# A change to a kernel

A Trainium2 kernel in Tile for eight cores. Each change is traced through the code before it is run; then its result is given, and at the end why.

## The inputs

From the reference program:

~~~python
kernel_name = 'mk_adj_ffn_d1_adj_r2_b4f3a0'
_drawn_inputs = setup_float32
def setup_float32(seed: int=0):
    np.random.seed(seed)
    _w = jnp.asarray
    def _rec_inputs():
        import jax
        import jax.numpy as jnp
        _gk = jax.random.key(0)
        x = -0.0002928 + 1 * jax.random.normal(jax.random.fold_in(_gk, 1), (3327, 256), jnp.float32)
        _a = jax.random.bernoulli(jax.random.fold_in(_gk, 2), 0.00480914, (3327, 3327))
        _af = _a.astype(jnp.float32)
        adj = _af
        return (x, adj)
    x, adj = _rec_inputs()
    def _L0_gnn_setup():
        import jax, jax.numpy as jnp
        import numpy as np
        N = 4096
        D_IN = 256
        HEADS = 8
        DPH = 256 // HEADS
        EDGE_P = 0.01
        key = jax.random.key(0)
        k1, k2, k3 = jax.random.split(key, 3)
        H = jax.random.normal(k1, (N, D_IN), dtype=jnp.float32)
        adj = (jax.random.uniform(k2, (N, N)) < EDGE_P).astype(jnp.float32)
        limit = float(np.sqrt(6.0 / (D_IN + DPH)))
        W = jax.random.uniform(k3, (HEADS, D_IN, DPH), jnp.float32, -limit, limit)
        b = jnp.zeros((HEADS, DPH), jnp.float32)
        return {'H': H, 'adj': adj, 'W': W, 'b': b}
    _L0_gnn_all = _L0_gnn_setup()
    _L0_gnn_in = {k: v for k, v in _L0_gnn_all.items() if k in ('W', 'b')}
    del _L0_gnn_all
    def _L0_ffn_setup():
        import jax, jax.numpy as jnp
        import numpy as np
        B, S, D, H, E = (4, 512, 256, 1024, 8)
        key = jax.random.key(0)
        ks = jax.random.split(key, 7)
        scale = 1.0 / np.sqrt(D)
        return {'x': jax.random.normal(ks[0], (B, S, D), dtype=jnp.float32), 'Wg': jax.random.normal(ks[1], (D, E), dtype=jnp.float32) * scale, 'bg': jnp.zeros((E,), dtype=jnp.float32), 'W1': jax.random.normal(ks[2], (E, D, H), dtype=jnp.float32) * scale, 'b1': jnp.zeros((E, H), dtype=jnp.float32), 'W2': jax.random.normal(ks[3], (E, H, D), dtype=jnp.float32) * (1.0 / np.sqrt(H)), 'b2': jnp.zeros((E, D), dtype=jnp.float32)}
    _L0_ffn_all = _L0_ffn_setup()
    _L0_ffn_in = {k: v for k, v in _L0_ffn_all.items() if k in ('Wg', 'bg', 'W1', 'b1', 'W2', 'b2')}
    del _L0_ffn_all
    return {'x': x, 'adj': adj, 'L0_gnn_W': _L0_gnn_in['W'], 'L0_gnn_b': _L0_gnn_in['b'], 'L0_ffn_Wg': _L0_ffn_in['Wg'], 'L0_ffn_bg': _L0_ffn_in['bg'], 'L0_ffn_W1': _L0_ffn_in['W1'], 'L0_ffn_b1': _L0_ffn_in['b1'], 'L0_ffn_W2': _L0_ffn_in['W2'], 'L0_ffn_b2': _L0_ffn_in['b2']}
def setup_float32(seed=0):
    import zlib
    import numpy as np
    out = dict(_drawn_inputs(seed))
    spreads = {'L0_gnn_b': (0.0, 0.403),
     'L0_ffn_bg': (0.0, 0.721),
     'L0_ffn_b1': (0.0, 0.8),
     'L0_ffn_b2': (0.0, 0.8)}
    factors = {}
    for name, (base, spread) in spreads.items():
        noise = np.random.default_rng([zlib.crc32(name.encode()), seed]).standard_normal(out[name].shape)
        drawn = base * np.exp(spread * noise) if base else spread * noise
        out[name] = jnp.asarray(drawn.astype(out[name].dtype))
    for name, factor in factors.items():
        out[name] = (out[name] * factor).astype(out[name].dtype)
    return out
def setup_inputs():
    return {k: jnp.asarray(v).astype(jnp.bfloat16) for k, v in setup_float32(0).items()}
~~~

## The kernel

This version passes the check below. Parts that the changes do not touch are left out, as marked.

~~~python
import numpy as np
import ml_dtypes
import concourse.bass as bass
import concourse.tile as tile
from concourse import mybir
from concourse.libnrt import PhysicalAddress, get_dma_mask_from_physical, logical_to_physical_core_id
F32, BF16, F16, I32 = mybir.dt.float32, mybir.dt.bfloat16, mybir.dt.float16, mybir.dt.int32
ALU = mybir.AluOpType
ACTF = mybir.ActivationFunctionType
AX = mybir.AxisListType
ET = mybir.EngineType
N, D, E, H = 3327, 256, 8, 1024
TP, NT = 104, 4
R = TP * NT
NC = 26
# ... lines 16 to 24 stand in the diff
def row_start(r):
    return r * (N - R) // 7
# ... lines 27 to 49 stand in the diff
    V, S, G, PE = nc.vector, nc.scalar, nc.gpsimd, nc.tensor
    out = outs[0]
    x, adj = ins["x"], ins["adj"]
    cb, cf = _consts()
    cb_d = nc.inline_tensor(cb, name="cb")
    cf_d = nc.inline_tensor(cf, name="cf")
    with (
        tc.sbuf_pool(name="const", bufs=1) as cp,
        tc.sbuf_pool(name="big", bufs=1) as bp,
        tc.sbuf_pool(name="work", bufs=3) as wp,
        tc.psum_pool(name="pp", bufs=1) as pp,
        tc.manual_schedule(),
    ):
        cbf = cp.tile([128, cb.shape[1]], BF16, name="cbf")
        ident = cbf[:, 0:128]
# ... lines 65 to 72 stand in the diff
            return 128 * c - (c >= 4)
        def load_x(c0, c1, eng=S):
            lo = chunk_row(c0)
            eng.dma_start(xr[:, c0:c1, :], x[lo:lo + (c1 - c0) * 128, :].rearrange("(c p) d -> p c d", p=128))
        def load_adj(c0, c1):
            lo = chunk_row(c0)
            nc.sync.dma_start_transpose(at[:, c0:c1, :], adj[bass.ds(start, R), lo:lo + (c1 - c0) * 128])
        xl = bp.tile([TP + 1, NT, D], BF16, name="xl")
        gw = cp.tile([128, 2, 8, 32], BF16, name="gw")
# ... lines 82 to 88 stand in the diff
        G.dma_start(br[80:82, :], ins["L0_gnn_b"][:, :].rearrange("h e -> (h e)").rearrange("(c p) -> c p", p=128))
# ... lines 90 to 103 stand in the diff
        S.preload_act_table_set("natural_log_exp_and_others")
        pid = nc.sync.partition_id()
        start = nc.sync.snap((pid * (N - R)) // 7, min_val=0, max_val=N - R)
        load_adj(*GROUPS[0])
        load_adj(*GROUPS[1])
        nc.sync.dma_start(cbf[:], cb_d[:, :])
        load_x(*GROUPS[3], nc.sync)
        load_gw(0)
        load_gw(1)
        load_adj(*GROUPS[2])
        nc.sync.dma_start(xl[0:TP, :, :], x[bass.ds(start, R), :].rearrange("(t p) d -> p t d", t=NT))
# ... lines 115 to 137 stand in the diff
        zt = bp.tile([128, 2, R], BF16, name="zt")
        epst = cp.tile([128, 1], F32, name="epst")
        G.memset(epst[:], EPS)
# ... lines 141 to 143 left out
        x2 = [pp.tile([TP, 2, D], F32, name=f"x2{i}") for i in range(2)]
        def misc(shape, dtype, name):
            return pp.tile(shape, dtype, name=name, tag="misc")
        wps = misc([128, 512], F32, "wps")
        for _ in range(15):
# ... lines 149 to 155 left out
        def stats(g, prev):
            c0, c1 = GROUPS[g]
            n = c1 - c0
            st = wp.tile([128, n, 6], F32, name="st", tag="st")
            mv = wp.tile([128, n, 2], F32, name="mv", tag="mv")
            for i in range(n):
# ... lines 162 to 169 stand in the diff
            rstd = rstd_of(mv[:, :, 1], n, 128, "rstd")
            nmr = wp.tile([128, n], F32, name="nmr", tag="nmr")
            return mv, rstd, nmr
        def minus(mv, rstd, nmr):
            V.scalar_tensor_tensor(nmr[:], mv[:, :, 0], -1.0, rstd[:], op0=ALU.mult, op1=ALU.mult)
        def norm(g, sts):
            mv, rstd, nmr = sts
            c0, c1 = GROUPS[g]
            for c in range(c0, c1):
                i = c - c0
                m = NE[g][i]
                if m == "A":
                    S.activation(xn[:, c, :], xr[:, c, :], ACTF.Identity,
                                 bias=nmr[:, i:i + 1], scale=rstd[:, i:i + 1])
                else:
                    (V if m == "V" else G).tensor_scalar(
                        xn[:, c, :], xr[:, c, :], mv[:, i, 0:1], rstd[:, i:i + 1],
                        op0=ALU.subtract, op1=ALU.mult)
# ... lines 188 to 194 stand in the diff
        with (
            tc.psum_pool(name="ptr", bufs=2) as ptr,
            tc.psum_pool(name="pz", bufs=1) as pz,
        ):
            zps = [pz.tile([128, R], F32, name=f"zps{k}") for k in range(2)]
            def mac(c):
                for k in range(2):
                    PE.matmul(zps[k][:], lhsT=xn[:, c, k * 128:(k + 1) * 128], rhs=at[:, c, :],
# ... lines 203 to 207 left out
            def prep_a():
# ... lines 209 to 211 left out
                for a in range(2):
                    for k in range(2):
                        PE.transpose(pr["wtp"][:, a, k * 128:(k + 1) * 128], gwf[k][:, a * 128:(a + 1) * 128], ident)
            def prep_b():
                pb = pr["cm"]
                V.tensor_scalar(nbc[:, :, 0:8], pb[:, 0:64].rearrange("p (e c) -> p e c", c=8),
                                -1.0, None, op0=ALU.mult)
                V.tensor_scalar(nbc[:, :, 8:10], pb[:, 64:80].rearrange("p (e c) -> p e c", c=2),
                                -1.0, None, op0=ALU.mult)
# ... lines 221 to 226 stand in the diff
                    PE.matmul(pr["cm"][:], lhsT=onesd, rhs=wg[:, k, :], start=(k == 0), stop=(k == 1))
                pr["xl"] = ptr.tile([128, 2, R], BF16, name="xltp", tag="tr")
                for k in range(2):
                    for t in range(NT):
                        PE.transpose(pr["xl"][:, k, t * TP:(t + 1) * TP], xl[0:TP, t, k * 128:(k + 1) * 128],
# ... lines 232 to 251 left out
            def prep_x2():
                for i in range(2):
                    PE.matmul(x2[i][:].rearrange("p t d -> p (t d)"), lhsT=ident1,
                              rhs=xl[:, 2 * i:2 * i + 2, :].rearrange("p t d -> p (t d)"), start=True, stop=False)
            def prep_lg():
                lg = misc([TP, NT, 2, E], F32, "lg")
                PE.matmul(lg[:].rearrange("p t h e -> p (t h e)"), lhsT=ones[0:1, 0:TP], rhs=zrow,
                          start=True, stop=False)
                for t in range(NT):
                    for k in range(2):
# ... lines 262 to 267 stand in the diff
                if g < NG:
                    mv = stats(g, sts.get(g - 1))
                else:
                    minus(*sts[g - 1])
                if g >= 1:
                    norm(g - 1, sts.pop(g - 1))
# ... lines 274 to 284 stand in the diff
                if g == 2:
                    prep_a()
# ... lines 287 to 293 left out
            HR = R // 2
            for h in range(2):
# ... lines 296 to 302 stand in the diff
        PT = bp.tile([128, NQ, R], BF16, name="PT")
        slB = bp.tile([128, R], F16, name="slB")
        xs = bp.tile([128, NQ, 2, 128], BF16, name="xs")
        yb = bp.tile([128, NQ, D], BF16, name="yb")
        with (
            tc.psum_pool(name="ph", bufs=2) as ph,
            tc.psum_pool(name="p1", bufs=1) as p1,
        ):
            def misc2(shape, dtype, name):
                return p1.tile(shape, dtype, name=name, tag="yt")
# ... lines 313 to 318 left out
            for t in range(NT):
                for k in range(2):
                    PE.matmul(lg[:, t, :, :], lhsT=zt[:, k, t * TP:(t + 1) * TP], rhs=gh[:, :, k, :],
                              start=False, stop=(t == NT - 1 and k == 1))
            def dummies(n):
                d = ph.tile([128, 512], F32, name="dmy", tag="hp")
                for _ in range(n):
# ... lines 326 to 332 stand in the diff
            ls = cp.tile([TP, NT, E], F32, name="ls")
            V.tensor_copy(ls[:], lg[:, :, 0, :])
            for t in range(NT):
                V.bn_aggr(mv2[:, t, :], st2[:, t, :])
            V.tensor_tensor(ls[:], ls[:], lg[:, :, 1, :], op=ALU.add)
            rstd2 = rstd_of(mv2[:, :, 1], NT, TP, "rstd2")
# ... lines 339 to 345 stand in the diff
            def xn2_of(t):
                S.activation(xn2[:, t, :], x2[t // 2][:, t % 2, :], ACTF.Identity,
                             bias=nmr2[:, t:t + 1], scale=rstd2[:, t:t + 1])
            xn2_of(0)
            xn2_of(1)
            def bct(a, p=TP):
                return a.unsqueeze(2).broadcast_to([p, NT, E])
            oh = cp.tile([TP, NT, E], F32, name="oh")
            ohb = cp.tile([TP, NT, E], BF16, name="ohb")
            fi = cp.tile([TP, NT], F32, name="fi")
            V.tensor_tensor(oh[:], l[:], bct(mx[:]), op=ALU.is_equal)
            V.tensor_tensor(oh[:], oh[:], w8v, op=ALU.mult)
            V.tensor_reduce(fi[:], oh[:], axis=AX.X, op=ALU.max)
            V.tensor_tensor(ohb[:], w8v, bct(fi[:]), op=ALU.is_equal)
            PE.matmul(cnt[0:TP, 0, :], lhsT=tri, rhs=ohb[:].rearrange("p t e -> p (t e)"), start=False, stop=False)
            for t in range(NT - 1):
                PE.matmul(rk[:, t + 1:, :], lhsT=ones[0:TP, 0:TP],
# ... lines 363 to 372 stand in the diff
            xn2_of(2)
            xn2_of(3)
            se = cp.tile([TP, NT], F32, name="se")
            sc16 = cp.tile([TP, NT], F16, name="sc16")
            scs = cp.tile([128, NQ], F32, name="scs")
            rs = cp.tile([TP, NT, E], F32, name="rs")
            rr = cp.tile([TP, NT], F32, name="rr")
            V.tensor_tensor(rs[:], rk, ohb[:], op=ALU.mult)
            V.tensor_reduce(rr[:], rs[:], axis=AX.X, op=ALU.add)
            um = cp.tile([TP, NT], F32, name="um")
            slo = cp.tile([TP, NT], F32, name="slo")
            M = E * CAP
            def one_hots(lo, hi):
                for t in range(NT):
                    V.tensor_scalar(P[:, t, lo:hi], codes[0:TP, lo:hi], rr[:, t:t + 1], None, op0=ALU.is_equal)
            one_hots(0, 128)
            V.tensor_reduce(se[:], dl[:], axis=AX.X, op=ALU.add)
            with nc.allow_low_precision(reason="score in fp16"):
                V.reciprocal(sc16[:], se[:])
            ge = cp.tile([128, E, NOV], F32, name="ge")
# ... lines 393 to 448 stand in the diff
                for k, xp in enumerate((xpa, xpb)):
                    for t in range(NT):
                        PE.matmul(xp[:], lhsT=xn2[:, t, k * 128:(k + 1) * 128], rhs=P[:, t, 0:128],
                                  start=(t == 0), stop=(t == NT - 1))
                    (S.copy if k == 0 else V.tensor_copy)(xs[:, 0, k, :], xp[:])
                one_hots(128, 256)
                one_hots(256, M)
            def counts():
                for t in range(NT):
                    PE.matmul(cnt[:, 1, 0:E], lhsT=ones[0:TP, :], rhs=ohb[:, t, :], start=(t == 0), stop=(t == NT - 1))
            def scores(q, dst):
# ... lines 460 to 510 stand in the diff
                    for d in range(2):
# ... lines 512 to 517 stand in the diff
                                 bias=c1[:, d:d + 1])
            def back(q, quick=False):
                ysq = yss.pop(q)
                yt = p1.tile([128, D], BF16, name="yt", tag="yt")
                for d in range(2):
                    PE.transpose(yt[:, d * 128:(d + 1) * 128], ysq[:, d, :], ident)
                if quick:
                    S.activation(yb[:, q, 0:128], yt[:, 0:128], ACTF.Copy, scale=scs[:, q:q + 1])
# ... lines 526 to 594 stand in the diff
        with tc.collective(replica_groups=[list(range(8))], shared_outs=[every[:]], sems=8) as cc:
            for arm in tc.SwitchCoreId([ET.Pool, ET.SP], n=256):
                rank = arm.logical % 8
                phys = [logical_to_physical_core_id(arm.logical - rank + r, arm.node_id_4) for r in range(8)]
                masks = [get_dma_mask_from_physical(phys[r], phys[0]) for r in range(8)]
                if rank == 0:
# ... lines 601 to 609 stand in the diff
~~~

## The check

Each version is built for the chip and then run in the instruction-level simulator with its race detector on. The run must end, and the outputs must be finite and agree with the reference within bounds. A version can fail by a data race, a semaphore race, a deadlock, NaN or inf, wrong values, a read of memory that it has not written, or a refusal by the build. The simulator fills memory that was never written with NaN and refuses most reads of bytes that still belong to an earlier tile. Tile gives a tile its slot at its first write; tiles of one tag take their slots in the order in which the code first writes them, while other ready work may be reordered; a deadlock over slots is found when the kernel is built.

## Change 1, to the kernel above

~~~diff
--- before.py
+++ after.py
@@ -16,9 +16,11 @@
 GROUPS = [(c, min(c + 4, NC)) for c in range(0, NC, 4)]
 CAP = 64
 NOV = 6
-NB = E + NOV
-NQ = NB // 2
-SLOTS = NB * CAP
+EARLY = 5
+NJ = 2 * NOV
+NQ = 7
+NL = E // 2 + NOV
+SLOTS = NQ * 2 * CAP
 FAR = 4096.0
 CODE = 512
 EPS = 1e-5
@@ -27,23 +29,23 @@
 def input_shard_spec():
     return {}
 def _consts():
-    c = np.zeros((128, 128 + TP + 128 + 128 + 32 + TP), np.float32)
+    c = np.zeros((128, 128 + TP + 128 + 128 + TP), np.float32)
     c[:, :128] = np.eye(128)
     k, m = np.meshgrid(np.arange(TP), np.arange(TP), indexing="ij")
     c[:TP, 128:128 + TP] = (k < m)
     c[:, 128 + TP:256 + TP] = 1.0
     c[:, 256 + TP:384 + TP] = 1.0 / D
-    c[:, 384 + TP:416 + TP] = np.tile(CODE * np.arange(E) - 2048, NT)
-    c[:, 416 + TP:] = np.eye(128)[:, :TP]
-    c[TP, 416 + TP:] = 1.0
+    c[:, 384 + TP:] = np.eye(128)[:, :TP]
+    c[TP, 384 + TP:] = 1.0
     w8 = np.tile(8.0 - np.arange(E), NT)
-    jr = np.repeat(np.arange(NOV), E)
+    late = np.arange(E) >= EARLY
+    jr = (np.arange(NJ)[:, None] - NOV * late[None, :]).reshape(-1)
     thr = np.tile(np.arange(1, NOV + 1) * CAP, E)
-    ex = np.tile(np.arange(E), NOV)
-    k64 = CODE * np.arange(E) - 2048 - (FAR + CAP * (E - 1))
-    f = np.concatenate([w8, jr, thr, ex, np.ones(E), k64])
+    ex = (np.arange(E)[None, :] - EARLY * (np.arange(NJ) >= NOV)[:, None]).reshape(-1)
+    k64 = CODE * np.arange(E) - 2048 - (FAR + CAP * (E - 1)) - CAP * NOV * late
+    f = np.concatenate([w8, jr, thr, ex, np.arange(E) != EARLY, k64])
     f = np.broadcast_to(f, (128, f.size))
-    f = np.concatenate([f, np.arange(128)[:, None] + 128 * np.arange(NQ)[None, :]], axis=1)
+    f = np.concatenate([f, np.arange(128)[:, None] + 128 * np.arange(NL)[None, :]], axis=1)
     return c.astype(ml_dtypes.bfloat16), np.ascontiguousarray(f.astype(np.float32))
 def kernel(tc, ins, outs):
     nc = tc.nc
@@ -65,8 +67,7 @@
         tri = cbf[0:TP, 128:128 + TP]
         ones = cbf[:, 128 + TP:256 + TP]
         onesd = cbf[:, 256 + TP:384 + TP]
-        e64row = cbf[0:1, 384 + TP:416 + TP]
-        ident1 = cbf[0:TP + 1, 416 + TP:416 + 2 * TP]
+        ident1 = cbf[0:TP + 1, 384 + TP:384 + 2 * TP]
         xr = bp.tile([128, NC, D], BF16, name="xr")
         at = bp.tile([128, NC, R], BF16, name="at")
         def chunk_row(c):
@@ -82,7 +83,7 @@
         gwf = [gw[:, k, :, :].rearrange("p h e -> p (h e)") for k in range(2)]
         br = cp.tile([82, 128], BF16, name="br")
         wg = cp.tile([128, 2, E], BF16, name="wg")
-        bg = cp.tile([TP, E], BF16, name="bg")
+        bg = cp.tile([128, E], BF16, name="bg")
         cfs = cp.tile([128, cf.shape[1]], F32, name="cfs")
         G.dma_start(br[0:64, :], ins["L0_ffn_b1"][:, :].rearrange("e (c p) -> (e c) p", p=128))
         G.dma_start(br[64:80, :], ins["L0_ffn_b2"][:, :].rearrange("e (c p) -> (e c) p", p=128))
@@ -90,14 +91,18 @@
         G.dma_start(wg[:], ins["L0_ffn_Wg"][:, :].rearrange("(k p) e -> p k e", p=128))
         G.dma_start(xl[TP:TP + 1, :, :], ins["L0_gnn_b"][:, :].rearrange("h e -> (h e)").unsqueeze(0).unsqueeze(0)
                     .broadcast_to([1, NT, D]))
-        G.dma_start(bg[:], ins["L0_ffn_bg"][:].unsqueeze(0).broadcast_to([TP, E]))
+        G.dma_start(bg[:], ins["L0_ffn_bg"][:].unsqueeze(0).broadcast_to([128, E]))
         def load_gw(k):
             nc.sync.dma_start(gw[:, k, :, :], ins["L0_gnn_W"][:, k * 128:(k + 1) * 128, :].rearrange("h p e -> p h e"))
-        w1 = bp.tile([128, E, 2, H], BF16, name="w1")
-        w2 = bp.tile([128, E, 8, D], BF16, name="w2")
-        def load_w(e):
-            nc.sync.dma_start(w1[:, e, :, :], ins["L0_ffn_W1"][e].rearrange("(k p) h -> p k h", p=128))
-            nc.sync.dma_start(w2[:, e, :, :], ins["L0_ffn_W2"][e].rearrange("(c p) d -> p c d", p=128))
+        w1 = [bp.tile([128, n, 2, H], BF16, name=f"w1{i}") for i, n in enumerate((EARLY, E - EARLY))]
+        w2 = [bp.tile([128, n, 8, D], BF16, name=f"w2{i}") for i, n in enumerate((EARLY, E - EARLY))]
+        def at_place(w, p):
+            return w[p // EARLY][:, p % EARLY]
+        pmi = cp.tile([1, 1], I32, name="pmi")
+        def load_w(p, packed):
+            e = nc.sync.snap((packed // 8 ** (7 - p)) % 8, min_val=0, max_val=7)
+            nc.sync.dma_start(at_place(w1, p), ins["L0_ffn_W1"][bass.ds(e, 1)].rearrange("o (k p) h -> p (o k) h", p=128))
+            nc.sync.dma_start(at_place(w2, p), ins["L0_ffn_W2"][bass.ds(e, 1)].rearrange("o (c p) d -> p (o c) d", p=128))
         load_x(0, 2, nc.sync)
         load_x(2, 4)
         load_x(4, 12)
@@ -115,23 +120,25 @@
         load_x(*GROUPS[4], nc.sync)
         load_adj(*GROUPS[3])
         load_x(*GROUPS[5], nc.sync)
-        load_adj(*GROUPS[4])
-        load_x(*GROUPS[6], nc.sync)
-        load_adj(*GROUPS[5])
-        nc.sync.dma_start(cfs[:], cf_d[:, :])
-        load_adj(*GROUPS[6])
-        for e in range(E):
-            load_w(e)
+        def load_rest():
+            load_adj(*GROUPS[4])
+            load_x(*GROUPS[6], nc.sync)
+            load_adj(*GROUPS[5])
+            nc.sync.dma_start(cfs[:], cf_d[:, :])
+            packed = nc.values_load(pmi[0:1, 0:1], engines=(ET.SP,), min_val=0, max_val=8 ** 8 - 1)
+            load_adj(*GROUPS[6])
+            for p in range(E):
+                load_w(p, packed)
         codes = cp.tile([128, E * CAP], F16, name="codes")
-        iota = cp.tile([128, NOV * CAP], F16, name="iota")
+        iota = cp.tile([128, NJ * CAP], F16, name="iota")
         ident16 = cp.tile([TP, TP], F16, name="ident16")
         w8v = cfs[0:TP, 0:32].rearrange("p (t e) -> p t e", e=E)
-        jrs = cfs[:, 32:80].rearrange("p (j e) -> p j e", e=E)
-        thrs = cfs[:, 80:128].rearrange("p (e i) -> p e i", i=NOV)
-        exs = cfs[:, 128:176].rearrange("p (j e) -> p j e", e=E)
-        on8 = cfs[:, 176:184]
-        k64 = cfs[0:TP, 184:192]
-        iop = cfs[:, 192:192 + NQ]
+        jrs = cfs[:, 32:128].rearrange("p (j e) -> p j e", e=E)
+        thrs = cfs[:, 128:176].rearrange("p (e i) -> p e i", i=NOV)
+        exs = cfs[:, 176:272].rearrange("p (j e) -> p j e", e=E)
+        on8 = cfs[:, 272:280]
+        k64 = cfs[:, 280:288]
+        iop = cfs[:, 288:288 + NL]
         wov1 = bp.tile([128, 4, 2, H], BF16, name="wov1")
         wov2 = bp.tile([128, 4, 8, D], BF16, name="wov2")
         xn = bp.tile([128, NC, D], BF16, name="xn")
@@ -162,8 +169,12 @@
                 V.bn_stats(st[:, i, :], xr[:, c0 + i, :])
                 if i == 1 and prev is not None:
                     minus(*prev)
+                if g >= 2:
+                    next(steps, None)
             for i in range(n):
                 V.bn_aggr(mv[:, i, :], st[:, i, :])
+                if g >= 2:
+                    next(steps, None)
             return mv
         def scales(g, mv):
             n = GROUPS[g][1] - GROUPS[g][0]
@@ -188,7 +199,21 @@
                 if c == 4:
                     V.memset(xn[0:1, c, :], 0.0)
         nbc = cp.tile([128, E, 10], F32, name="nbc")
+        nbp = cp.tile([128, E, 10], F32, name="nbp")
+        bp8 = cp.tile([128, 4, 10, E], F32, name="bp8")
         gbc = cp.tile([128, 2], F32, name="gbc")
+        ia = cp.tile([128, E, E], F32, name="ia")
+        ib = cp.tile([128, E, E], F32, name="ib")
+        G.iota(ia[:], [[1, E], [0, E]], base=0, channel_multiplier=0, allow_small_or_imprecise_dtypes=True)
+        G.iota(ib[:], [[0, E], [1, E]], base=0, channel_multiplier=0, allow_small_or_imprecise_dtypes=True)
+        r0 = cp.tile([128, E, E], F32, name="r0")
+        r1 = cp.tile([128, E, E], F32, name="r1")
+        place = cp.tile([128, E], F32, name="place")
+        op8 = cp.tile([128, E, E], F32, name="op8")
+        crow = cp.tile([1, NT * E], BF16, name="crow")
+        lrow = cp.tile([128, E], F32, name="lrow")
+        eights = cp.tile([1, E], F32, name="eights")
+        G.memset(eights[:], 8.0)
         xlt = bp.tile([128, 2, R], BF16, name="xlt")
         wgh = cp.tile([128, 2, 2, E], BF16, name="wgh")
         gh = cp.tile([128, 2, 2, E], BF16, name="gh")
@@ -221,6 +246,33 @@
                 V.tensor_copy(gbc[:], pb[:, 80:82])
                 pr["wt"] = cp.tile([128, 2, D], BF16, name="wt")
                 S.copy(pr["wt"][:], pr["wtp"][:])
+            def places():
+                b1 = bg[:].unsqueeze(1).broadcast_to([128, E, E])
+                b0 = bg[:].unsqueeze(2).broadcast_to([128, E, E])
+                r2 = cp.tile([128, E, E], F32, name="r2")
+                pm = cp.tile([1, E, E], F32, name="pm")
+                pr1 = cp.tile([1, E], F32, name="pr1")
+                pr2 = cp.tile([1, E], F32, name="pr2")
+                V.tensor_tensor(r1[:], ia[:], ib[:], op=ALU.is_gt)
+                yield V.tensor_tensor(r0[:], b1, b0, op=ALU.is_ge)
+                V.tensor_tensor(r2[:], b1, b0, op=ALU.is_gt)
+                yield V.tensor_tensor(r0[:], r0[:], r1[:], op=ALU.mult)
+                yield V.tensor_tensor(r0[:], r0[:], r2[:], op=ALU.max)
+                yield V.tensor_reduce(place[:], r0[:], axis=AX.X, op=ALU.add)
+                yield V.tensor_tensor(op8[:], ia[:], place[:].unsqueeze(1).broadcast_to([128, E, E]), op=ALU.is_equal)
+                V.tensor_scalar(crow[:].rearrange("p (t e) -> p t e", e=E),
+                                place[0:1, :].unsqueeze(1).broadcast_to([1, NT, E]),
+                                float(CODE), -2048.0, op0=ALU.mult, op1=ALU.add)
+                yield V.tensor_tensor(pm[:], op8[0:1], ib[0:1], op=ALU.mult)
+                V.tensor_scalar(lrow[:], place[:], float(CODE), CAP - 2048.0, op0=ALU.mult, op1=ALU.add)
+                yield V.tensor_reduce(pr1[:], pm[:], axis=AX.X, op=ALU.add)
+                yield V.tensor_tensor_scan(pr2[:], eights[:], pr1[:], 0.0, op0=ALU.mult, op1=ALU.add)
+                yield V.tensor_copy(pmi[:], pr2[:, E - 1:E])
+            def biases(h):
+                G.tensor_tensor(bp8[:], op8[:, 4 * h:4 * h + 4].unsqueeze(2).broadcast_to([128, 4, 10, E]),
+                                nbc[:].rearrange("p e c -> p c e").unsqueeze(1).broadcast_to([128, 4, 10, E]), op=ALU.mult)
+            def biases2(h):
+                V.tensor_reduce(nbp[:, 4 * h:4 * h + 4, :], bp8[:], axis=AX.X, op=ALU.add)
             def prep_c():
                 pr["cm"] = misc([128, E], F32, "cm")
                 for k in range(2):
@@ -262,6 +314,7 @@
                         PE.matmul(lg[:, t, :, :], lhsT=xlt[:, k, t * TP:(t + 1) * TP], rhs=wgh[:, :, k, :],
                                   start=False, stop=False)
                 return lg
+            steps = places()
             sts = {}
             NG = len(GROUPS)
             for g in range(NG + 1):
@@ -274,11 +327,19 @@
                 if g < NG:
                     sts[g] = scales(g, mv)
                 if g == 3:
+                    for _ in steps:
+                        pass
+                    load_rest()
                     prep_b()
                 if g == 4:
                     prep_d()
+                    biases(0)
                 if g == 5:
                     prep_f()
+                    biases2(0)
+                    biases(1)
+                if g == 6:
+                    biases2(1)
                 if g >= 1:
                     for c in range(*GROUPS[g - 1]):
                         mac(c)
@@ -296,7 +357,7 @@
                 V.tensor_copy(zt[:, 0, h * HR:(h + 1) * HR], zps[0][:, h * HR:(h + 1) * HR])
                 S.copy(zt[:, 1, h * HR:(h + 1) * HR], zps[1][:, h * HR:(h + 1) * HR])
         G.iota(codes[:], [[CODE, E], [1, CAP]], base=-2048, channel_multiplier=0, allow_small_or_imprecise_dtypes=True)
-        G.iota(iota[:], [[1, NOV * CAP]], base=E * CAP, channel_multiplier=0, allow_small_or_imprecise_dtypes=True)
+        G.iota(iota[:], [[1, NJ * CAP]], base=E * CAP, channel_multiplier=0, allow_small_or_imprecise_dtypes=True)
         G.tensor_copy(ident16[:], ident[0:TP, 0:TP])
         xn2 = bp.tile([TP, NT, D], BF16, name="xn2")
         P = bp.tile([TP, NT, SLOTS], BF16, name="P")
@@ -326,7 +387,7 @@
                     PE.matmul(d[:], lhsT=warm[:, 0:128], rhs=warm[:], start=True, stop=True)
             cnt = misc2([128, 2, 32], F32, "cnt")
             rk = cnt[0:TP, 0, :].rearrange("p (t e) -> p t e", e=E)
-            PE.matmul(cnt[0:TP, 0, :], lhsT=ones[0:1, 0:TP], rhs=e64row, start=True, stop=False)
+            PE.matmul(cnt[0:TP, 0, :], lhsT=ones[0:1, 0:TP], rhs=crow[:], start=True, stop=False)
             dummies(10)
             for t in range(NT):
                 V.bn_stats(st2[:, t, :], x2[t // 2][:, t % 2, :])
@@ -339,7 +400,7 @@
             l = cp.tile([TP, NT, E], F32, name="l")
             V.tensor_tensor(l[:], ls[:], rstd2[:].unsqueeze(2).broadcast_to([TP, NT, E]), op=ALU.mult)
             nmr2 = cp.tile([TP, NT], F32, name="nmr2")
-            V.tensor_tensor(l[:], l[:], bg[:].unsqueeze(1).broadcast_to([TP, NT, E]), op=ALU.add)
+            V.tensor_tensor(l[:], l[:], bg[0:TP, :].unsqueeze(1).broadcast_to([TP, NT, E]), op=ALU.add)
             V.scalar_tensor_tensor(nmr2[:], mv2[:, :, 0], -1.0, rstd2[:], op0=ALU.mult, op1=ALU.mult)
             mx = cp.tile([TP, NT], F32, name="mx")
             V.tensor_reduce(mx[:], l[:], axis=AX.X, op=ALU.max)
@@ -363,10 +424,6 @@
                           rhs=ohb[:, t:t + 1, :].broadcast_to([TP, NT - 1 - t, E]),
                           start=False, stop=(t == NT - 2))
             dummies(5)
-            lim = cp.tile([TP, NT], F32, name="lim")
-            V.tensor_scalar(lim[:], fi[:], -float(CODE), float(CODE * E - 2048 + CAP), op0=ALU.mult, op1=ALU.add)
-            lo0 = cp.tile([TP, NT], F32, name="lo0")
-            V.tensor_scalar(lo0[:], fi[:], float(CODE - CAP), 2048.0 - (CODE - CAP) * E, op0=ALU.mult, op1=ALU.add)
             dl = cp.tile([TP, NT, E], F32, name="dl")
             V.tensor_tensor(dl[:], l[:], bct(mx[:]), op=ALU.subtract)
             S.activation(dl[:], dl[:], ACTF.Exp)
@@ -393,56 +450,79 @@
             ke = cp.tile([128, E], F32, name="ke")
             ki = cp.tile([128, E], F32, name="ki")
             kx = cp.tile([128, E], F32, name="kx")
+            kp = cp.tile([128, E], F32, name="kp")
             kb = cp.tile([TP, E], F32, name="kb")
+            ct = cp.tile([128, E], F32, name="ct")
+            lm = cp.tile([TP, NT, E], F32, name="lm")
+            lim = cp.tile([TP, NT], F32, name="lim")
             shi = cp.tile([TP, NT], F32, name="shi")
             sl16 = cp.tile([TP, NT], F16, name="sl16")
-            a0 = cp.tile([128, NOV, E], F32, name="a0")
-            a1 = cp.tile([128, NOV, E], F32, name="a1")
-            bov = cp.tile([128, NOV, 10], F32, name="bov")
-            bpr = cp.tile([128, NOV, 10, E], F32, name="bpr")
-            exf = cp.tile([1, NOV], F32, name="exf")
-            exi = cp.tile([1, NOV + 1], I32, name="exi")
+            a0 = cp.tile([128, NJ, E], F32, name="a0")
+            a1 = cp.tile([128, NJ, E], F32, name="a1")
+            bov = cp.tile([128, 6, 10], F32, name="bov")
+            bpr = bp8
+            exf = cp.tile([1, NJ + 3], F32, name="exf")
+            exi = cp.tile([1, NJ + 3], I32, name="exi")
             def bj(a):
-                return a.unsqueeze(1).broadcast_to([128, NOV, E])
+                return a.unsqueeze(1).broadcast_to([128, NJ, E])
+            def block_biases(js, ks):
+                n = len(js)
+                G.tensor_tensor(bpr[:, 0:n], a0[:, js[0]:js[0] + n].unsqueeze(2).broadcast_to([128, n, 10, E]),
+                                nbp[:].rearrange("p e c -> p c e").unsqueeze(1).broadcast_to([128, n, 10, E]),
+                                op=ALU.mult)
+                return lambda: V.tensor_reduce(bov[:, ks[0]:ks[0] + n], bpr[:, 0:n], axis=AX.X, op=ALU.add)
+            def late_one_hots(q, j):
+                lo = q * 128
+                for t in range(NT):
+                    yield V.tensor_scalar(P[:, t, lo:lo + 128], iota[0:TP, j * CAP:j * CAP + 128], shi[:, t:t + 1], None,
+                                          op0=ALU.is_equal)
             def last_tables():
-                yield V.tensor_tensor(ge[:], cnt[:, 1, 0:E].unsqueeze(2).broadcast_to([128, E, NOV]), thrs,
-                                      op=ALU.is_gt)
-                yield V.tensor_reduce(ke[:], ge[:], axis=AX.X, op=ALU.add)
-                V.tensor_tensor(um[:], rr[:], lim[:], op=ALU.is_ge)
-                V.tensor_tensor(slo[:], rr[:], lo0[:], op=ALU.add)
-                yield V.tensor_tensor_scan(ki[:], on8, ke[:], 0.0, op0=ALU.mult, op1=ALU.add)
+                V.tensor_tensor(r0[:], op8[:], cnt[:, 1, 0:E].unsqueeze(1).broadcast_to([128, E, E]), op=ALU.mult)
+                yield V.tensor_tensor(lm[:], ohb[:], lrow[0:TP, :].unsqueeze(1).broadcast_to([TP, NT, E]), op=ALU.mult)
+                V.tensor_reduce(ct[:], r0[:], axis=AX.X, op=ALU.add)
+                yield V.tensor_reduce(lim[:], lm[:], axis=AX.X, op=ALU.add)
+                V.tensor_tensor(ge[:], ct[:].unsqueeze(2).broadcast_to([128, E, NOV]), thrs, op=ALU.is_gt)
+                yield V.tensor_tensor(um[:], rr[:], lim[:], op=ALU.is_ge)
+                V.tensor_reduce(ke[:], ge[:], axis=AX.X, op=ALU.add)
+                yield V.scalar_tensor_tensor(slo[:], lim[:], -0.875, rr[:], op0=ALU.mult, op1=ALU.add)
+                V.tensor_tensor_scan(ki[:], on8, ke[:], 0.0, op0=ALU.mult, op1=ALU.add)
+                yield V.tensor_scalar(slo[:], slo[:], 312.0, None, op0=ALU.add)
+                V.tensor_tensor(kx[:], ki[:], ke[:], op=ALU.subtract)
+                yield V.tensor_tensor(a1[:], jrs, bj(ki[:]), op=ALU.is_ge)
+                V.tensor_tensor(a0[:], jrs, bj(kx[:]), op=ALU.is_ge)
+                yield V.scalar_tensor_tensor(kp[:], kx[:], float(CAP), k64, op0=ALU.mult, op1=ALU.subtract)
+                V.tensor_tensor(a0[:], a0[:], a1[:], op=ALU.subtract)
+                yield V.tensor_tensor(r1[0:TP], op8[0:TP].rearrange("p a e -> p e a"),
+                                      kp[0:TP, :].unsqueeze(1).broadcast_to([TP, E, E]), op=ALU.mult)
+                bias = block_biases(range(4), range(4))
+                V.tensor_tensor(a1[0:1], a0[0:1], exs[0:1], op=ALU.mult)
+                V.tensor_scalar(exf[:, NJ + 2:NJ + 3], ki[0:1, EARLY - 1:EARLY], -4.0, 0.0, op0=ALU.add, op1=ALU.max)
+                V.tensor_copy(exf[:, NJ:NJ + 1], ki[0:1, EARLY - 1:EARLY])
+                yield V.tensor_reduce(kb[:], r1[0:TP], axis=AX.X, op=ALU.add)
+                V.tensor_reduce(exf[:, 0:NJ], a1[0:1], axis=AX.X, op=ALU.add)
+                V.tensor_copy(exf[:, NJ + 1:NJ + 2], ki[0:1, E - 1:E])
+                V.tensor_tensor(exf[:, NJ + 2:NJ + 3], exf[:, NJ + 2:NJ + 3], ki[0:1, E - 1:E], op=ALU.add)
+                yield V.tensor_tensor(rs[:], ohb[:], kb[:].unsqueeze(1).broadcast_to([TP, NT, E]), op=ALU.mult)
+                V.tensor_copy(exi[:], exf[:])
+                yield V.tensor_reduce(shi[:], rs[:], axis=AX.X, op=ALU.add)
                 V.scalar_tensor_tensor(slo[:], um[:], FAR, slo[:], op0=ALU.mult, op1=ALU.add)
-                yield V.tensor_tensor(kx[:], ki[:], ke[:], op=ALU.subtract)
-                V.tensor_tensor(a1[:], jrs, bj(ki[:]), op=ALU.is_ge)
-                yield V.tensor_tensor(a0[:], jrs, bj(kx[:]), op=ALU.is_ge)
-                V.scalar_tensor_tensor(kb[:], kx[0:TP, :], float(CAP), k64, op0=ALU.mult, op1=ALU.subtract)
-                V.tensor_copy(exi[:, NOV:NOV + 1], ki[0:1, E - 1:E])
-                yield V.tensor_tensor(a0[:], a0[:], a1[:], op=ALU.subtract)
-                V.tensor_tensor(rs[:], ohb[:], kb[:].unsqueeze(1).broadcast_to([TP, NT, E]), op=ALU.mult)
-                G.tensor_tensor(bpr[:], a0[:].unsqueeze(2).broadcast_to([128, NOV, 10, E]),
-                                nbc[:].rearrange("p e c -> p c e").unsqueeze(1).broadcast_to([128, NOV, 10, E]),
-                                op=ALU.mult)
-                yield V.tensor_tensor(a1[0:1], a0[0:1], exs[0:1], op=ALU.mult)
-                V.tensor_reduce(shi[:], rs[:], axis=AX.X, op=ALU.add)
-                yield V.tensor_reduce(exf[:], a1[0:1], axis=AX.X, op=ALU.add)
-                V.tensor_tensor(shi[:], shi[:], rr[:], op=ALU.add)
-                yield V.tensor_copy(exi[:, 0:NOV], exf[:])
-                V.scalar_tensor_tensor(shi[:], um[:], -FAR, shi[:], op0=ALU.mult, op1=ALU.add)
-                yield V.tensor_tensor(sl16[:], slo[:], shi[:], op=ALU.min)
+                yield V.tensor_tensor(shi[:], shi[:], rr[:], op=ALU.add)
+                yield V.scalar_tensor_tensor(shi[:], um[:], -FAR, shi[:], op0=ALU.mult, op1=ALU.add)
+                V.tensor_tensor(sl16[:], slo[:], shi[:], op=ALU.min)
+                yield from late_one_hots(4, 0)
+                yield bias()
                 broadcast_slots()
-                for t in range(NT):
-                    yield V.tensor_scalar(P[:, t, M:], iota[0:TP, :], shi[:, t:t + 1], None, op0=ALU.is_equal)
-                yield V.tensor_reduce(bov[:], bpr[:], axis=AX.X, op=ALU.add)
-                for q in range(NQ - 1):
-                    yield unsort_table(q)
+                yield from late_one_hots(5, 2)
+                for q in (0, 1, 2, 4, 3, 5):
+                    yield unsort_table(q, q)
             def broadcast_slots():
                 sp = misc2([128, R], F32, "sp")
                 for t in range(NT):
                     PE.matmul(sp[:, t * TP:(t + 1) * TP], lhsT=sl16[:, t:t + 1].broadcast_to([TP, 128]),
                               rhs=ident16[:], start=True, stop=True)
                 S.copy(slB[:], sp[:])
-            def unsort_table(q):
-                V.tensor_scalar(PT[:, q, :], slB[:], iop[:, q:q + 1], None, op0=ALU.is_equal)
+            def unsort_table(q, ql):
+                V.tensor_scalar(PT[:, q, :], slB[:], iop[:, ql:ql + 1], None, op0=ALU.is_equal)
             def sort_first():
                 xpa = p1.tile([128, 128], F32, name="xpa", tag="xp")
                 xpb = p1.tile([128, 128], F32, name="xpb", tag="yp")
@@ -460,51 +540,47 @@
                 for t in range(NT):
                     PE.matmul(dst, lhsT=P[:, t, q * 128:(q + 1) * 128], rhs=sc16[:, t:t + 1],
                               start=(t == 0), stop=(t == NT - 1))
-                S.copy(scs[:, q:q + 1], dst)
             def sort(q):
                 xp = p1.tile([128, 2 * 128 + 1], F32, name="xp", tag="xp")
                 for k in range(2):
                     for t in range(NT):
                         PE.matmul(xp[:, k * 128:(k + 1) * 128], lhsT=xn2[:, t, k * 128:(k + 1) * 128],
                                   rhs=P[:, t, q * 128:(q + 1) * 128], start=(t == 0), stop=(t == NT - 1))
+                scores(q, xp[:, 256:257])
                 S.copy(xs[:, q, :, :].rearrange("p k s -> p (k s)"), xp[:, 0:256])
-                scores(q, xp[:, 256:257])
+                S.copy(scs[:, q:q + 1], xp[:, 256:257])
+            def stage1(k, ex, lst):
+                V.tensor_copy(wov1[:, k % 4, :, :], w1[lst][:, bass.ds(ex, 1)].rearrange("p o k h -> p (o k) h"))
+            def stage2(k, ex, lst):
+                (V if k % 2 == 0 else G).tensor_copy(
+                    wov2[:, k % 4, :, :], w2[lst][:, bass.ds(ex, 1)].rearrange("p o c d -> p (o c) d"))
+            def main_block(p):
+                return p // 2, p % 2, at_place(w1, p), at_place(w2, p), nbp[:, p, :]
+            def late_block(k):
+                return 4 + k // 2, k % 2, wov1[:, k % 4], wov2[:, k % 4], bov[:, k, :]
             hts, yss = {}, {}
-            exv = []
-            def stage1(j):
-                V.tensor_copy(wov1[:, j % 4, :, :], w1[:, bass.ds(exv[j], 1)].rearrange("p o k h -> p (o k) h"))
-            def stage2(j):
-                (V if j % 2 == 0 else G).tensor_copy(
-                    wov2[:, j % 4, :, :], w2[:, bass.ds(exv[j], 1)].rearrange("p o c d -> p (o c) d"))
-            def weights(b):
-                if b < E:
-                    return w1[:, b], w2[:, b], nbc[:, b, :]
-                return wov1[:, (b - E) % 4], wov2[:, (b - E) % 4], bov[:, b - E, :]
-            def ffn1(b):
-                w1e, _, nb = weights(b)
-                q, i = divmod(b, 2)
+            def ffn1(blk, first=False):
+                q, i, w1e, _, nb = blk
                 hp = ph.tile([128, 8, CAP], F32, name="hp", tag="hp")
                 ht = wp.tile([128, 8, CAP + 1], BF16, name="ht", tag="ht")
-                hts[b] = ht
-                for k, c in ([(k, c) for k in range(2) for c in range(8)] if b == 0 else
+                hts[q, i] = ht
+                for k, c in ([(k, c) for k in range(2) for c in range(8)] if first else
                              [(k, c) for c in range(8) for k in range(2)]):
-                        PE.matmul(hp[:, c, :], lhsT=w1e[:, k, c * 128:(c + 1) * 128],
-                                  rhs=xs[:, q, k, i * CAP:(i + 1) * CAP],
-                                  start=(k == 0 and (b > 0 or c == 0)), stop=(k == 1 and (b > 0 or c == 7)))
+                    PE.matmul(hp[:, c, :], lhsT=w1e[:, k, c * 128:(c + 1) * 128],
+                              rhs=xs[:, q, k, i * CAP:(i + 1) * CAP],
+                              start=(k == 0 and (c == 0 or not first)), stop=(k == 1 and (c == 7 or not first)))
                 G.tensor_scalar(ht[:, :, CAP], nb[:, 0:8], -1.0, None, op0=ALU.mult)
                 V.tensor_tensor(ht[:, :, 0:CAP], hp[:], nb[:, 0:8].unsqueeze(2).broadcast_to([128, 8, CAP]),
                                 op=ALU.max)
-            def ffn2(b, quick=False):
-                _, w2e, nb = weights(b)
-                q, i = divmod(b, 2)
-                ht = hts.pop(b)
+            def ffn2(blk, quick=False):
+                q, i, _, w2e, nb = blk
+                ht = hts.pop((q, i))
                 yp = (misc([128, 2, CAP + 1], F32, "yp1") if i else
                       p1.tile([128, 2, CAP + 1], F32, name="yp", tag="yp"))
                 for d in range(2):
                     for c in range(8):
                         PE.matmul(yp[:, d, :], lhsT=w2e[:, c, d * 128:(d + 1) * 128], rhs=ht[:, c, :],
                                   start=(c == 0), stop=(c == 7))
-                c1 = wp.tile([128, 2], F32, name="c1", tag="c1")
                 if i == 0:
                     yss[q] = wp.tile([128, 2, 128], BF16, name="ysq", tag="ysq")
                 if quick:
@@ -512,6 +588,7 @@
                         V.tensor_scalar(yss[q][:, d, i * CAP:(i + 1) * CAP], yp[:, d, 0:CAP], yp[:, d, CAP:CAP + 1],
                                         nb[:, 8 + d:9 + d], op0=ALU.add, op1=ALU.subtract)
                     return
+                c1 = wp.tile([128, 2], F32, name="c1", tag="c1")
                 V.tensor_tensor(c1[:], yp[:, :, CAP], nb[:, 8:10], op=ALU.subtract)
                 for d in range(2):
                     S.activation(yss[q][:, d, i * CAP:(i + 1) * CAP], yp[:, d, 0:CAP], ACTF.Identity,
@@ -526,69 +603,87 @@
                     V.tensor_scalar(yb[:, q, 128:256], yt[:, 128:256], scs[:, q:q + 1], None, op0=ALU.mult)
                 else:
                     S.activation(yb[:, q, :], yt[:], ACTF.Copy, scale=scs[:, q:q + 1])
-            def unsort(q):
+            def unsort(q, stop=False):
                 for t in range(NT):
                     PE.matmul(x2[t // 2][:, t % 2, :], lhsT=PT[:, q, t * TP:(t + 1) * TP], rhs=yb[:, q, :],
-                              start=False, stop=(q >= NQ - 2 and t % 2 == 1), skip_group_check=True)
-            NB0, NQ0 = NB - 2, NQ - 1
-            LAG = 7
-            FILL = [1, 3, 3, 3, 4, 3, 5] + [1] * 8
+                              start=False, stop=(stop and t % 2 == 1), skip_group_check=True)
+            WHY = "a sum over the places of one-hot row times place number"
+            def late_pair(lst, j):
+                _, ex = nc.values_load_multi_w_load_instructions(
+                    exi[0:1, lst * NOV + j:lst * NOV + j + 2], engines=(ET.DVE, ET.Pool), min_val=0,
+                    max_val=(EARLY, E - EARLY)[lst] - 1, skip_runtime_bounds_check_because=WHY)
+                for i in range(2):
+                    stage1(4 + i, ex[i], lst)
+                    stage2(4 + i, ex[i], lst)
+                jj = lst * NOV + j
+                bias = block_biases(range(jj, jj + 2), range(4, 6))
+                bias()
+                for _ in late_one_hots(6, jj):
+                    pass
+                unsort_table(6, 4 + jj // 2)
+                sort(6)
+                ffn1(late_block(4))
+                ffn1(late_block(5))
+                ffn2(late_block(4))
+                ffn2(late_block(5))
+                back(6)
+                unsort(6)
+            ORDER = [main_block(p) for p in range(6)] + [late_block(0), late_block(1), main_block(6),
+                                                         late_block(2), late_block(3), main_block(7)]
+            SORT = {0: 1, 2: 2, 4: 3, 5: 4, 7: 5}
+            BACK = {3: 0, 5: 1, 7: 2, 9: 4}
+            UNSORT = {7: 0, 8: 1, 9: 2, 11: 4}
+            FILL = [1, 4, 4, 5, 5, 4, 3] + [1] * 8
             sort_first()
             fill = last_tables()
-            def registers():
-                _, v = nc.values_load_multi_w_load_instructions(
-                    exi[0:1, 0:NOV], engines=(ET.DVE, ET.Pool), min_val=0, max_val=E - 1,
-                    skip_runtime_bounds_check_because="a sum over the experts of one-hot row times expert number")
-                exv.extend(v)
-                return nc.values_load(exi[0:1, NOV:NOV + 1], engines=(ET.PE, ET.DVE, ET.Activation, ET.Pool),
-                                      min_val=0, max_val=NOV)
-            for b in range(NB0):
-                ffn1(b)
-                if b == 0:
+            ALLE = (ET.PE, ET.DVE, ET.Activation, ET.Pool)
+            for n, blk in enumerate(ORDER):
+                ffn1(blk, first=(n == 0))
+                if n == 0:
                     counts()
-                    scores(0, p1.tile([128, 1], F32, name="sp0", tag="yp")[:])
-                if b % 2 == 0 and b // 2 + 1 < NQ0:
-                    sort(b // 2 + 1)
-                if b >= 1:
-                    ffn2(b - 1)
-                for _ in range(FILL[b]):
+                    sp0 = p1.tile([128, 1], F32, name="sp0", tag="yp")
+                    scores(0, sp0[:])
+                    S.copy(scs[:, 0:1], sp0[:])
+                if n == 4:
+                    _, exa = nc.values_load_multi_w_load_instructions(
+                        exi[0:1, 0:4], engines=(ET.DVE, ET.Pool), min_val=0, max_val=EARLY - 1,
+                        skip_runtime_bounds_check_because=WHY)
+                    extra = nc.values_load(exi[0:1, NJ + 2:NJ + 3], engines=ALLE, min_val=0, max_val=2 * NOV)
+                if n in SORT:
+                    sort(SORT[n])
+                if n >= 1:
+                    ffn2(ORDER[n - 1])
+                for _ in range(FILL[n]):
                     next(fill, None)
-                if b == 5:
-                    nov = registers()
-                if b == E - 1:
-                    stage1(0)
-                    stage1(1)
-                    stage2(1)
-                    stage2(0)
-                if E <= b <= E + 1:
-                    stage1(b - E + 2)
-                    stage2(b - E + 2)
-                if b >= 3 and b % 2 == 1:
-                    back((b - 3) // 2)
-                if LAG <= b < NB0 - 1:
-                    unsort(b - LAG)
+                if n in (5, 8):
+                    k = 0 if n == 5 else 2
+                    for kk in (k, k + 1):
+                        stage1(kk, exa[kk], 0)
+                    for kk in (k + 1, k):
+                        stage2(kk, exa[kk], 0)
+                if n in BACK:
+                    back(BACK[n])
+                if n in UNSORT:
+                    unsort(UNSORT[n])
             for _ in fill:
                 pass
-            ffn2(NB0 - 1, quick=True)
-            unsort(NQ0 - 2)
-            with tc.If(nov > NOV - 2):
-                for j in (NOV - 2, NOV - 1):
-                    stage1(j)
-                    stage2(j)
-                unsort_table(NQ - 1)
-                sort(NQ - 1)
-                for b in (NB - 2, NB - 1):
-                    ffn1(b)
-                for b in (NB - 2, NB - 1):
-                    ffn2(b)
-                back(NQ - 1)
-                unsort(NQ - 1)
-            back(NQ0 - 1, quick=True)
-            unsort(NQ0 - 1)
+            back(5)
+            ffn2(ORDER[-1], quick=True)
+            unsort(5)
+            with tc.If(extra > 0):
+                na = nc.values_load(exi[0:1, NJ:NJ + 1], engines=ALLE, min_val=0, max_val=NOV)
+                nb = nc.values_load(exi[0:1, NJ + 1:NJ + 2], engines=ALLE, min_val=0, max_val=NOV)
+                with tc.If(na > 4):
+                    late_pair(0, 4)
+                for j in (0, 2, 4):
+                    with tc.If(nb > j):
+                        late_pair(1, j)
+            back(3, quick=True)
+            unsort(3, stop=True)
             fin = bp.tile([TP, NT * D], BF16, name="fin")
             S.copy(fin[:, 0:2 * D], x2[0][:].rearrange("p t d -> p (t d)"))
             V.tensor_copy(fin[:, 2 * D:], x2[1][:].rearrange("p t d -> p (t d)"))
-        every = bp.tile([TP, 8, NT * D], BF16, name="every")
+        every = bp.tile([TP, 7, NT * D], BF16, name="every")
         def store(r, src):
             nc.sync.dma_start(out[row_start(r):row_start(r) + R, :].rearrange("(t p) d -> p t d", t=NT),
                               src.rearrange("p (t d) -> p t d", t=NT))
@@ -601,9 +696,9 @@
                     store(0, fin[:])
                     cc.wait_entry_barrier(synchronizes=[every[:]])
                     for r in range(1, 8):
-                        cc.wait_inc(cc.sems[r], masks[r].bit_count(), acquire=[every[:, r, :]])
-                        store(r, every[:, r, :])
+                        cc.wait_inc(cc.sems[r], masks[r].bit_count(), acquire=[every[:, r - 1, :]])
+                        store(r, every[:, r - 1, :])
                 else:
                     to = PhysicalAddress.from_phys(phys[0], node_id=arm.node_id_4)
-                    cc.remote_dma(every[:, rank, :], fin[:], remote_sem=cc.sems[rank], pid=to.pnc,
+                    cc.remote_dma(every[:, rank - 1, :], fin[:], remote_sem=cc.sems[rank], pid=to.pnc,
                                   routing_id=to.rid, dma_engine_mask=masks[rank])
~~~

### Trace

1. Hunks in order.
- Constants: `EARLY=5`, `NJ=12`, `NQ=7`, `NL=10`, `SLOTS=896`. `cb` loses 32 columns; `cf` gets new `jr`, `ex`, `on8`, `k64`, `iop`.
- `bg` goes to 128 partitions. `w1`, `w2` split into lists of 5 and 3. `load_w` takes an expert from a register, out of `pmi`.
- `load_rest` defers late loads to g == 3; `cfs` views move.
- `places`, `biases`, `biases2` add `place`, `op8`, `crow`, `lrow`, `nbp`, `bp8`.
- `rk` is seeded by `crow`. `last_tables` is rewritten with two lists of late blocks.
- `ffn1` and `ffn2` take block tuples, `sort` and `unsort` a chunk number; `ORDER`, `SORT`, `BACK`, `UNSORT`, `FILL` drive them; nested `If`s.
- `every` shrinks to 7 rows, indexed `rank - 1`.

2. Does `places` yield a permutation? `ia[a,b]=a`, `ib[a,b]=b`. `r0` is `bg[b]>=bg[a]` times `a>b`, then max with `bg[b]>bg[a]`. The sum over b counts the experts ahead of a, and ties break by index, so `place` is a permutation. `op8[a,e]` is `a==place[e]`. `pm` summed gives the expert at each place. The scan forms state*8 + pr1, at most 8^8-1 = 2^24-1, exact in fp32. `packed // 8 ** (7 - p) % 8` recovers place p's expert. This closes.

3. Is `pmi` written before SP reads it? There are nine yields. Group 2's `stats` advances eight times and group 3's finishes; `for _ in steps: pass` precedes `load_rest()`. Group 4's adj is loaded at g = 3 and `mac` reads it at g = 5; group 6's x is loaded before `stats(6)`. `cfs` is loaded in `load_rest`, and its first printed reader, `w8v`, comes after the loop. All writers are traced before readers, so Tile supplies the waits.

4. Biases: `nbc` is written in `prep_b` at g = 3. `biases(0)` at g = 4 fills `bp8` on GpSimd (SBUF only, legal); `biases2(0)` at g = 5 reduces it before `biases(1)` refills it; `biases2(1)` runs at g = 6. Every row of `nbp` is written before `ffn1`.

5. Codes: `crow` = 512*place - 2048, multiples of 512, exact in bf16. `rr` = 512p - 2048 + rank, and `codes` holds 512b - 2048 + i, so slots follow place. `lim` = 512p - 1984. `slo` = rr - 0.875*lim + 312 = 64p + rank. Correct.

6. Late slots: `ct` is the count by place, and `ke` at most 6. `on8` is zero at index 5, so the scan restarts there. With R = 416 tokens the overflow blocks total at most 6, so each list fits six. For a late place, `k64` also subtracts 384. `shi` = 64kx + 4544 + 384*late + rank, and after -4096 for overflow it is 512 + 64(kx + 6*late) + rank - 64. `iota` starts at 512 with 768 entries; the top value is 1279, exact in fp16. Tokens without overflow have shi at least 4544, so the `min` takes `slo`. `iop` has ten columns covering 0 to 1279.

7. Is `exi` complete? `exf` columns 0:12, 12, 13 and 14 are all written before `V.tensor_copy(exi[:], exf[:])`, which runs on the way to yield 11. FILL sums before n = 4 to 1+4+4+5 = 14, so `values_load` at n == 4 follows it. List 0 gives at most 4 and list 1 at most 2, matching the maxima. Unused blocks get index 0 of their list and all-zero P columns: finite, no effect.

8. Are late P columns, bias and tables ready? Yields 14 to 17 write P chunk 4, 18 is `bias()`, 19 to 22 write chunk 5, 23 to 28 the PT tables in order 0, 1, 2, 4, 3, 5. After n = 4 the count is 19, so `sort(4)` at n = 5 is covered. After n = 6 it is 26, so `sort(5)` at n = 7 and `unsort(0)` at n = 7 are covered; `unsort(4)` at n = 11 follows yield 26. The staging at n = 5 fills wov 0 and 1 before `late_block(0)` at n = 6; n = 8 fills 2 and 3 before n = 9.

9. PSUM tags of one slot: `cnt` (tag "yt") is last read at yield 1; `back(0)` takes the tag at n = 3, `sp` at n = 4, `back(1)` at n = 5. Each is evacuated before the next. `sp0` follows `xpb` under "yp" and is copied before `ffn2`. In `sort`, scores now write `xp[:, 256:257]` before the copies. The start flag clears the bits of the bank only, not the data, as the Trainium skill's PSUM page states, so columns 0:256 survive. `r0` reads only one PSUM operand.

10. Can `ysq` (three slots) deadlock? Allocations go q0, q1, q2, q4, q3, q5, then q6 up to four times. q3 starts at n = 9 and lives until `back(3, quick=True)` after the `If`. `back(4)` at n = 9 and `back(5)` before the `If` free two slots; each q6 is freed by its own `back(6)`. At most one of three is held, so a free slot exists at every q6. `ht` holds at most two of three. `c1` below the quick return changes nothing.

11. Late pairs: `late_pair(0,4)` uses columns 4 and 5, list 1 uses 6 + j. wov slots 0 and 1, P chunk 6, `xs[6]`, `bov[4:6]` are rewritten each pair, and their readers are in program order. `extra` is max(early - 4, 0) + late, which covers both inner conditions. Blocks 0 to 3 of list 0 always run. `nb` in the outer scope does not reach the unpacked local.

12. Space, printed tiles. Big: xr 13312, at 21632, xl 2048, w1 and w2 65536, wov 32768, xn 13312, zt and xlt 3328, xn2 2048, P 7168, PT 5824, slB 832, xs and yb 7168, fin 2048, every 14336: 191360. Const about 14.1 KB with gw, work about 5.2 KB. That is near 210.7 KB against about 212,800 bytes, some left-out tiles to add. Growth is about 3.4 KB less 2048 for `every`, near 1.3 KB. The exact total depends on left-out lines, so no refusal is shown.

13. Exchange: ranks 1 to 7 write `every[:, rank - 1, :]`, and rank 0 acquires `every[:, r - 1, :]` on `sems[r]`. Seven rows suffice and the index matches.

14. Weighing: no wrong value or unwritten read was found. The riskiest new access is the register-driven weight load from `pmi`, closed by draining `steps` before `load_rest()`. What remains is the tight SBUF total, and slot choice for `ysq` over several q6 tiles. A pass is the forecast.

Verdict before the run: it passes the check (chance of passing: 77 in 100).

### Result

The version deadlocked.

~~~text
concourse.bass_interp.DeadlockException: Deadlock detected!
Tile ysq_1457 (needed by I-1340, BassTileConditionalBlock from kernel.py::673) is waiting for a slot of tag 'ysq' (without tag= or offset=, a tile's tag is its name) of pool 'work' (bufs=3); only 1 of that tag's slots is held (by ysq_1213), but this control-flow block can't start until as many are free as its body uses.
If the tiles on a line above must be live at the same time, raise bufs= for their tag or give some of them another tag.
Core 0, ins I-1864, InstMatmult from kernel.py::600 deadlocked waiting for instruction I-1732, InstMatmult from kernel.py::600 to start in instruction I-1864
Core 0, ins I-1864, InstMatmult from kernel.py::600 deadlocked waiting for instruction I-1340, BassTileConditionalBlock from kernel.py::673 to start in instruction I-1864
Core 0, ins I-1864, InstMatmult from kernel.py::600 deadlocked waiting for instruction I-1856, InstMatmult from kernel.py::600 to start in instruction I-1864
Core 0, ins I-1865, InstMatmult from kernel.py::600 deadlocked waiting for instruction I-1608, InstMatmult from /op
~~~

## Trying a fix

The message says that the `tc.If(extra > 0)` block waits for slots of `ysq`: one of three is held, by `ysq_1213`, and the block starts only when as many are free as its body uses. The text is cut after that. The body now calls `late_pair` four times, so it takes four q6 tiles, where the old body took one; two free slots are evidently too few. The holder is q3's tile, allocated by `ffn2` at n = 9 and read by `back(3, quick=True)`, which is traced after the block under `tc.manual_schedule()`, so it cannot be freed first. The new four-pair body set this off; step 10 counted live tiles only. A repair must keep q3's result outside the tag. More slots could be claimed by the body too. `xs[:, 0]` has the same shape and dtype, and its readers end with the `ffn1` at n = 1.

~~~diff
--- before.py
+++ after.py
@@ -583,5 +583,5 @@
                                   start=(c == 0), stop=(c == 7))
                 if i == 0:
-                    yss[q] = wp.tile([128, 2, 128], BF16, name="ysq", tag="ysq")
+                    yss[q] = xs[:, 0] if q == 3 else wp.tile([128, 2, 128], BF16, name="ysq", tag="ysq")
                 if quick:
                     for d in range(2):
~~~

`back(4)` and `back(5)` precede the block, so all three `ysq` slots come free for its body. `hp` and `ht` have eight tiles each in that body and are not named in the message, so reuse inside a body seems to work. No SBUF is added. Both halves of q3 are written long after the last read of `xs[:, 0]`, and the block writes only `xs[:, 6]`. The risk left is a later fault that the deadlock hid. Chance of passing: 85 in 100.

The patched version passed the check.

The run confirms that with q3's result in `xs[:, 0]` the block can start on three free `ysq` slots; the patched version was not run on a chip. It cures the fault for the check and gives up no part of the change. The added order is that q3's writes wait for reads of `xs[:, 0]` that end at n = 1. The condition `q == 3` must follow `ORDER` if that list changes. Keeping q3's result outside the tag is not the only possible repair, as the text before the run has it: `back(3, quick=True)` traced before the block would also let the slot come free first. That was not run.

## Why change 1 failed

The message says it for `ysq`: this control-flow block can't start until as many of that tag's slots are free as its body uses. The patched run has the same four `ysq` tiles in the body and three free slots, so three suffice where two did not. `tc.manual_schedule()` keeps each engine's written order, and `back(3, quick=True)` also takes a `yt` tile, first written after the block's `yt` tiles. Before the change, a body with one pair needed one slot beside the held one.

On a chip. The build stops while the instructions are being ordered, so no program exists and nothing reaches a chip.

The trace in hindsight. Step 10 went wrong. It asked the right question, and its facts hold: q3 lives from n = 9 to `back(3, quick=True)`, q6 appears up to four times, and one of three slots is held.

The false part is the conclusion "so a free slot exists at every q6". It treats the four pairs as ordinary code taking and returning slots one by one. It was not checked whether the outer `If` must find its slots before it starts.

An `If` is scheduled as a discrete unit that nothing outside may interleave with. A count of the tiles that its body makes, set against the slots left by tiles that live across it, would have raised the doubt.

Step 11 unrolled the same four pairs and listed the buffers they rewrite, but not the tiles they allocate. Step 14 named slot choice for `ysq` as a remaining risk, yet did not follow it to the block's start.

To carry over. When a change puts more work inside an `If`, count for each tag every tile its whole body makes, nested blocks included, and compare that with the slots left free by tiles that live across the block; here, release inside the body did not bring the need down to the two free slots. A count above the free slots is a warning and not yet a fault: the patched body makes four `ysq` tiles and is built with all three slots of the tag free.
